# A change to a kernel

A Trainium2 kernel in Tile for eight cores. Each change is traced through the code before it is run; then its result is given, and at the end why.

## The inputs

From the reference program:

~~~python
kernel_name = 'mk_flamingo_gated_d1_seqx_r8_1c1614'
~~~

The reference program's inputs, by name, type and shape, before any split over the cores:

~~~text
x: bfloat16 [64, 128, 128]
ctx_512: bfloat16 [64, 77, 64]
g_xattn: bfloat16 [1]
g_ffn: bfloat16 [1]
L0_xattn_Wq: bfloat16 [128, 128]
L0_xattn_bq: bfloat16 [128]
L0_xattn_Wk: bfloat16 [64, 128]
L0_xattn_bk: bfloat16 [128]
L0_xattn_Wv: bfloat16 [64, 128]
L0_xattn_bv: bfloat16 [128]
L0_xattn_Wo: bfloat16 [128, 128]
L0_xattn_bo: bfloat16 [128]
L0_ffn_Wg: bfloat16 [128, 8]
L0_ffn_bg: bfloat16 [8]
L0_ffn_W1: bfloat16 [8, 128, 512]
L0_ffn_b1: bfloat16 [8, 512]
L0_ffn_W2: bfloat16 [8, 512, 128]
L0_ffn_b2: bfloat16 [8, 128]
~~~

## The kernel

This version passes the check below. Lines that stand in the diff are not repeated here, as marked.

~~~python
import numpy as np
import ml_dtypes
from concourse import mybir
AF = mybir.ActivationFunctionType
# ... lines 5 to 10 stand in the diff
def input_shard_spec():
    ax = ("core_a", "core_b", "hbm")
    return {"x": (ax, None, None), "ctx_512": (ax, None, None)}
def _consts():
    c = np.zeros((128, 196), np.float32)
    c[:, :128] = np.eye(128)
    on = np.zeros((128, 20, 3), np.float32)
    for u in range(20):
        t = u % 5
        for r in range(128):
            row = 128 * t + r
            if row < 8 * KV:
                on[r, u, row // KV - HB[t]] = 1.0
    c[:, 128:188] = on.reshape(128, 60)
    for p in range(128):
        c[p, 188 + (p // 8) % 8] = 1.0
    return c.astype(ml_dtypes.bfloat16)
def _head_rows():
    c = np.zeros((16, 2, 640), np.float32)
    for hf in range(2):
# ... lines 31 to 36 stand in the diff
    ET = mybir.EngineType
    AX = mybir.AxisListType
    out = outs[0]
    x, ctx = ins["x"], ins["ctx_512"]
    from contextlib import ExitStack
    with ExitStack() as es:
        cp = es.enter_context(tc.sbuf_pool(name="cp", bufs=1))
        wp = es.enter_context(tc.sbuf_pool(name="wp", bufs=2))
        big = es.enter_context(tc.psum_pool(name="big", bufs=2))
        yps = es.enter_context(tc.psum_pool(name="yps", bufs=2))
        mps = es.enter_context(tc.psum_pool(name="mps", bufs=2))
        cst = cp.tile([128, 196], BF, name="cst")
        ctab = nc.inline_tensor(_consts(), name="ctab")
        htab = nc.inline_tensor(_head_rows(), name="htab")
        hneg = cp.tile([16, 2, 640], BF, name="hneg")
        xs = [cp.tile([128, 2, 128], BF, name=f"xs{g}") for g in range(4)]
        xv = x[:, :, :].rearrange("(g b) t d -> g (b t) d", g=4)
        cx = cp.tile([KV, 8, 64], BF, name="cx")
        wq = cp.tile([128, 128], BF, name="wq")
        wk = cp.tile([64, 128], BF, name="wk")
        wv = cp.tile([64, 128], BF, name="wv")
        wo = cp.tile([128, 128], BF, name="wo")
        bqk = cp.tile([128, 2], BF, name="bqk")
        bvc = cp.tile([128, 1], BF, name="bvc")
        gts = cp.tile([128, 2], BF, name="gts")
        bor = cp.tile([1, 128], BF, name="bor")
        wg = cp.tile([128, 8], BF, name="wg")
        wgb = cp.tile([128, 8], BF, name="wgb")
        wgp = cp.tile([128, 8], BF, name="wgp")
        b2s = cp.tile([8, 128], BF, name="b2s")
        w1 = cp.tile([128, 8, 512], BF, name="w1")
        w1b = cp.tile([128, 8, 512], BF, name="w1b")
        w1p = cp.tile([128, 8, 512], BF, name="w1p")
        w2 = cp.tile([128, 8, 4, 128], BF, name="w2")
        mK = cp.tile([128, 8, KV], BF, name="mK")
        ident = cst[:, 0:128]
        oV = cst[:, 128:188].rearrange("p (u j) -> p u j", u=20)
        xn = [cp.tile([128, 2, 128], BF, name=f"xn{g}") for g in range(4)]
        x2n = [cp.tile([128, 2, 128], BF, name=f"x2n{g}") for g in range(4)]
        kbd = [cp.tile([128, 2, 640], BF, name=f"kbd{g}") for g in range(4)]
        vbd = [cp.tile([128, 20, 3, 9], BF, name=f"vbd{g}") for g in range(4)]
        nhalf = cp.tile([128, 4], F32, name="nhalf")
        ones = cp.tile([128, 1], F32, name="ones")
        onr = cp.tile([1, 128], BF, name="onr")
        flg = cp.tile([128, 4], F32, name="flg")
        bad = cp.tile([1, 1], mybir.dt.int32, name="bad")
        W1 = ins["L0_ffn_W1"][:, :, :].rearrange("e d f -> d e f")
        W2 = ins["L0_ffn_W2"][:, :, :].rearrange("e (p c) d -> p e c d", c=4)
        def xload(g, eng):
# ... lines 86 to 377 stand in the diff
                    every[g][:], o[g][:].rearrange("p j d -> p (j d)"), remote_sem=cc.sems[0], repeat="R p f -> S p R f"
                )
                cc.wait_inc(cc.sems[0], 16, acquire=[every[g][:]])
# ... lines 381 to 415 stand in the diff
~~~

## The check

Each version is built for the chip and then run in the instruction-level simulator with its race detector on. The run must end, and the outputs must be finite and agree with the reference within bounds. A version can fail by a data race, a semaphore race, a deadlock, NaN or inf, wrong values, a read of memory that it has not written, or a refusal by the build. The simulator fills memory that was never written with NaN and refuses most reads of bytes that still belong to an earlier tile. Tile gives a tile its slot at its first write; tiles of one tag take their slots in the order in which the code first writes them, while other ready work may be reordered; a deadlock over slots is found when the kernel is built.

## Change 1, to the kernel above

~~~diff
--- before.py
+++ after.py
@@ -5,6 +5,7 @@
 AL = mybir.AluOpType
 BF = mybir.dt.bfloat16
 F32 = mybir.dt.float32
+LAT = {"T": 230, "V": 140, "S": 200, "G": 170, "D": 0}
 HB = (0, 1, 3, 4, 5)
 NT = 5
 KV = 77
@@ -31,6 +32,130 @@
         for r in range(8 * KV):
             c[8 * hf + r // KV, hf, r] = -1.0
     return c.astype(ml_dtypes.bfloat16)
+class Lazy:
+    def __init__(self, pool, shape, dtype, name, tag=None, bufs=None):
+        self.args = (pool, shape, dtype, name, tag, bufs)
+        self.tag = tag or name
+        self.bufs = bufs
+        self.t = None
+    def __getitem__(self, k):
+        if self.t is None:
+            pool, shape, dtype, name, tag, bufs = self.args
+            self.t = pool.tile(shape, dtype, name=name, tag=self.tag, bufs=self.bufs)
+        return self.t[k]
+class Plan:
+    def __init__(self, tc, engines):
+        self.tc, self.engines = tc, engines
+        self.free = {k: 0.0 for k in engines}
+        self.done = {}
+        self.ring = {}
+        self.ops = []
+        self.direct = False
+    def op(self, engs, fn, r=(), w=(), pr=0.0):
+        if self.direct:
+            fn(self.engines[engs[0][0]])
+            return
+        self.ops.append(dict(engs=engs, fn=fn, r=list(r), w=list(w), pr=pr, i=len(self.ops)))
+    def build(self):
+        lastw, readers, users = {}, {}, {}
+        for o in self.ops:
+            deps = set()
+            for k in o["r"]:
+                if k in lastw:
+                    deps.add(lastw[k])
+                readers.setdefault(k, []).append(o["i"])
+            for k in o["w"]:
+                if k in lastw:
+                    deps.add(lastw[k])
+                for q in readers.get(k, ()):
+                    if q != o["i"]:
+                        deps.add(q)
+                lastw[k] = o["i"]
+                readers[k] = []
+            deps.discard(o["i"])
+            o["deps"] = deps
+            o["lz"] = []
+            for k in o["r"] + o["w"]:
+                z = k[0] if isinstance(k, tuple) else k
+                if isinstance(z, Lazy):
+                    users.setdefault(z, []).append(o["i"])
+                    if z not in o["lz"]:
+                        o["lz"].append(z)
+        self.users = users
+        tail = [0.0] * len(self.ops)
+        for o in reversed(self.ops):
+            t = tail[o["i"]] + o["engs"][0][1] + LAT[o["engs"][0][0]]
+            tail[o["i"]] = t
+            for d in o["deps"]:
+                tail[d] = max(tail[d], t)
+        for o in self.ops:
+            o["key"] = tail[o["i"]] + o["pr"]
+    def run(self, avail, slack=90.0):
+        self.build()
+        ops, fin, eng_of = self.ops, {}, {}
+        pending = set(range(len(ops)))
+        order = []
+        given = {}
+        def slot_time(z):
+            ring = self.ring.setdefault(z.tag, [])
+            if z in given or len(ring) < z.bufs:
+                return 0.0
+            old = ring[-z.bufs]
+            t = 0.0
+            for u in self.users.get(old, ()):
+                if u not in fin:
+                    return None
+                t = max(t, fin[u] + LAT[eng_of[u]])
+            return t
+        while pending:
+            best = {}
+            for i in pending:
+                o = ops[i]
+                if any(d not in fin for d in o["deps"]):
+                    continue
+                t0, ok = 0.0, True
+                for z in o["lz"]:
+                    s = slot_time(z)
+                    if s is None:
+                        ok = False
+                        break
+                    t0 = max(t0, s)
+                if not ok:
+                    continue
+                for k in o["r"] + o["w"]:
+                    t0 = max(t0, avail.get(k, 0.0))
+                pick = None
+                for e, c in o["engs"]:
+                    st = max(t0, self.free[e])
+                    for d in o["deps"]:
+                        l = LAT[eng_of[d]]
+                        if eng_of[d] == e:
+                            l = 0 if e == "T" else (130 if e == "V" else 60)
+                        st = max(st, fin[d] + l)
+                    if pick is None or st + c < pick[0] + pick[2]:
+                        pick = (st, e, c)
+                best.setdefault(pick[1], []).append((pick[0], -o["key"], i, pick[2]))
+            assert best, "no op can be placed"
+            e = min(best, key=lambda q: min(best[q])[0])
+            s0 = min(best[e])[0]
+            st, _, i, c = min((b for b in best[e] if b[0] <= s0 + slack), key=lambda b: (b[1], b[0]))
+            fin[i] = st + c
+            eng_of[i] = e
+            self.free[e] = st + c
+            for z in ops[i]["lz"]:
+                if z not in given:
+                    given[z] = True
+                    self.ring.setdefault(z.tag, []).append(z)
+            pending.discard(i)
+            order.append((i, e))
+        for i, e in order:
+            ops[i]["fn"](self.engines[e])
+        self.end = dict(self.free)
+        self.log = [(round(fin[i] ), e, i) for i, e in order]
+        self.ops = []
+        self.ring = {}
+def mm(*ns):
+    return sum(max(27.0, 0.515 * n + 1) for n in ns)
 def kernel(tc, ins, outs):
     nc = tc.nc
     V, S, G, T = nc.vector, nc.scalar, nc.gpsimd, nc.tensor
@@ -86,292 +211,360 @@
             eng.dma_start(out=xs[g][:], in_=xv[g].rearrange("(p j) d -> p j d", j=2))
         def col(dst, n, eng):
             eng.dma_start(out=dst, in_=ins[n][:].unsqueeze(1))
-        A, B = nc.sync, nc.scalar
+        A = nc.sync
         xload(0, A)
-        B.dma_start(out=cst[:], in_=ctab[:, :])
+        A.dma_start(out=cst[:], in_=ctab[:, :])
         A.dma_start(out=cx[:], in_=ctx[:, :, :].rearrange("b k c -> k b c"))
         A.dma_start(out=wk[:], in_=ins["L0_xattn_Wk"][:, :])
-        B.dma_start(out=wq[:], in_=ins["L0_xattn_Wq"][:, :])
+        A.dma_start(out=wq[:], in_=ins["L0_xattn_Wq"][:, :])
+        col(bqk[:, 1:2], "L0_xattn_bk", A)
         col(bqk[:, 0:1], "L0_xattn_bq", A)
-        col(bqk[:, 1:2], "L0_xattn_bk", A)
-        B.dma_start(out=wv[:], in_=ins["L0_xattn_Wv"][:, :])
+        A.dma_start(out=wv[:], in_=ins["L0_xattn_Wv"][:, :])
         xload(1, A)
-        A.dma_start(out=wo[:], in_=ins["L0_xattn_Wo"][:, :])
         A.dma_start(out=gts[:, 0:1], in_=ins["g_xattn"][:].partition_broadcast(128))
         A.dma_start(out=gts[:, 1:2], in_=ins["g_ffn"][:].partition_broadcast(128))
+        A.dma_start(out=wo[:], in_=ins["L0_xattn_Wo"][:, :])
+        col(bvc[:], "L0_xattn_bv", A)
+        A.dma_start(out=bor[:], in_=ins["L0_xattn_bo"][:].unsqueeze(0))
         xload(2, A)
         xload(3, A)
-        col(bvc[:], "L0_xattn_bv", A)
-        A.dma_start(out=bor[:], in_=ins["L0_xattn_bo"][:].unsqueeze(0))
         A.dma_start(out=w1p[127:128, :, :], in_=ins["L0_ffn_b1"][:, :].unsqueeze(0))
-        A.dma_start(out=wgp[127:128, :], in_=ins["L0_ffn_bg"][:].unsqueeze(0))
-        A.dma_start(out=wg[:], in_=ins["L0_ffn_Wg"][:, :])
-        A.dma_start(out=wgb[:], in_=ins["L0_ffn_Wg"][127, :].partition_broadcast(128))
         for e0 in (0, 4):
             es_ = slice(e0, e0 + 4)
             A.dma_start(out=w1[:, es_, :], in_=W1[:, es_, :])
             A.dma_start(out=w1b[:, es_, :], in_=ins["L0_ffn_W1"][es_, 127, :].partition_broadcast(128))
             A.dma_start(out=w2[:, es_, :, :], in_=W2[:, es_, :, :])
+            if e0 == 0:
+                A.dma_start(out=wgp[127:128, :], in_=ins["L0_ffn_bg"][:].unsqueeze(0))
+                A.dma_start(out=wg[:], in_=ins["L0_ffn_Wg"][:, :])
+                A.dma_start(out=wgb[:], in_=ins["L0_ffn_Wg"][127, :].partition_broadcast(128))
         A.dma_start(out=b2s[:], in_=ins["L0_ffn_b2"][:, :])
         A.dma_start(out=hneg[:], in_=htab[:, :, :])
-        V.memset(nhalf[:], -0.5)
-        V.memset(ones[:], 1.0)
-        V.memset(onr[:], 1.0)
+        pl = Plan(tc, {"T": T, "V": V, "S": S, "G": G})
+        op = pl.op
+        def W(shape, dtype, name, bufs=4):
+            return Lazy(wp, shape, dtype, name, bufs=bufs)
+        def M(shape, dtype, name):
+            return Lazy(mps, shape, dtype, name, tag="m", bufs=2)
+        def Y(shape, dtype, name):
+            return Lazy(yps, shape, dtype, name, tag="y", bufs=2)
+        def Big(shape, dtype, name):
+            return Lazy(big, shape, dtype, name, tag="b", bufs=2)
         tg = cp.tile([128, 2], F32, name="tg")
         bqf = cp.tile([128, 2], F32, name="bqf")
         wog = cp.tile([128, 128], BF, name="wog")
         bog = cp.tile([1, 128], BF, name="bog")
-        for g in range(4):
-            G.memset(x2n[g][:, :, 127:128], 1.0)
-            G.memset(kbd[g][:, :, 616:640], 0.0)
-        G.tensor_copy(mK[:], cst[:, 188:196].unsqueeze(2).to_broadcast([128, 8, KV]))
-        for g in range(4):
-            G.tensor_copy(vbd[g][:, :, :, 8], oV)
         ctR = cp.tile([64, 8, 3, KV], BF, name="ctR")
+        qT = [cp.tile([128, 2, 2, 64], BF, name=f"qT{g}") for g in range(4)]
+        x2 = [cp.tile([128, 2, 128], F32, name=f"x2{g}") for g in range(4)]
+        x2T = [cp.tile([128, 2, 128], BF, name=f"x2T{g}") for g in range(4)]
+        wgt = [cp.tile([128, 2, 8], F32, name=f"wgt{g}") for g in range(4)]
+        acc0 = [cp.tile([128, 2, 128], F32, name=f"acc{g}") for g in range(4)]
+        every = [cp.tile([128, 8, 256], BF, name=f"every{g}") for g in range(4)]
+        o = [cp.tile([128, 2, 128], BF, name=f"o{g}") for g in range(4)]
+        ov = out[:, :, :].rearrange("(r g b) t d -> g r (b t) d", r=8, g=4)
+        def BIAS(g):
+            return 9000.0 * (3 - g)
+        def small_consts():
+            op([("V", 20)], lambda e: e.memset(nhalf[:], -0.5), w=["nhalf"], pr=9e4)
+            op([("S", 75)], lambda e: e.activation(tg[:], nhalf[:, 0:2], AF.Tanh), r=["nhalf"], w=["tg"], pr=9e4)
+            op([("V", 20)], lambda e: e.memset(ones[:], 1.0), w=["ones"], pr=9e4)
+            op([("V", 140)], lambda e: e.memset(onr[:], 1.0), w=["onr"], pr=9e4)
+            for g in range(4):
+                op([("G", 40)], lambda e, g=g: e.memset(x2n[g][:, :, 127:128], 1.0), w=[("x2n1", g)], pr=9e4)
+                op([("G", 70)], lambda e, g=g: e.memset(kbd[g][:, :, 616:640], 0.0), w=[("kbdz", g)], pr=9e4)
+            op([("G", 640)], lambda e: e.tensor_copy(mK[:], cst[:, 188:196].unsqueeze(2).to_broadcast([128, 8, KV])),
+               r=["cst"], w=["mK"], pr=9e4)
+            for g in range(4):
+                op([("G", 270)], lambda e, g=g: e.tensor_copy(vbd[g][:, :, :, 8], oV), r=["cst"], w=[("vbd1", g)], pr=BIAS(g))
+            op([("V", 70)], lambda e: e.tensor_copy(bqf[:], bqk[:]), r=["bqk"], w=["bqf"], pr=9e4)
         def context(q):
-            pt = mps.tile([64, 4, 80], BF, tag="m", name="pctx")
-            for i in range(4):
-                T.transpose(pt[:, i, 0:KV], cx[:, 4 * q + i, :], ident[0:KV, 0:KV])
+            pt = M([64, 4, 80], BF, "pctx")
             b = slice(4 * q, 4 * q + 4)
-            V.tensor_copy(ctR[:, b, 0, :], pt[:, :, 0:KV])
-            S.copy(ctR[:, b, 1:3, :], pt[:, :, 0:KV].unsqueeze(2).to_broadcast([64, 4, 2, KV]))
-        def layernorm(src, dst, ncol, eng):
-            st = wp.tile([128, 2, 6], F32, name="st")
-            mv = wp.tile([128, 2, 2], F32, name="mv")
-            ve = wp.tile([128, 2], F32, name="ve")
-            rs = wp.tile([128, 2], F32, name="rs")
-            for j in range(2):
-                V.bn_stats(st[:, j, :], src[:, j, :])
-                V.bn_aggr(mv[:, j, :], st[:, j, :])
-            V.tensor_scalar(ve[:], mv[:, :, 1], 1e-5, None, op0=AL.add)
-            G.tensor_tensor(rs[:], ve[:], nhalf[:, 0:2], AL.pow)
-            for j in range(2):
-                eng.tensor_scalar(
+            pr = BIAS(2 * q)
+            def tr(e):
+                for i in range(4):
+                    e.transpose(pt[:, i, 0:KV], cx[:, 4 * q + i, :], ident[0:KV, 0:KV])
+            op([("T", mm(80, 80, 80, 80))], tr, r=["cx", "cst"], w=[pt], pr=pr)
+            op([("V", 225)], lambda e: e.tensor_copy(ctR[:, b, 0, :], pt[:, :, 0:KV]), r=[pt], w=[("c0", q)], pr=pr)
+            if q == 0:
+                op([("S", 564)], lambda e: e.copy(
+                    ctR[:, b, 1:3, :], pt[:, :, 0:KV].unsqueeze(2).to_broadcast([64, 4, 2, KV])),
+                    r=[pt], w=[("c1", q)], pr=pr)
+            else:
+                for rr in (1, 2):
+                    op([("G", 420)], lambda e, rr=rr: e.tensor_copy(ctR[:, b, rr, :], ctR[:, b, 0, :]),
+                       r=[("c0", q)], w=[("c1", q)], pr=pr)
+        def layernorm(src, ks, dst, kd, ncol, eng, pr):
+            st = W([128, 2, 6], F32, "st")
+            mv = W([128, 2, 2], F32, "mv")
+            ve = W([128, 2], F32, "ve")
+            rs = W([128, 2], F32, "rs")
+            for j in range(2):
+                op([("V", 202)], lambda e, j=j: e.bn_stats(st[:, j, :], src[:, j, :]), r=ks(j), w=[(st, j)], pr=pr)
+            for j in range(2):
+                op([("V", 75)], lambda e, j=j: e.bn_aggr(mv[:, j, :], st[:, j, :]), r=[(st, j)], w=[(mv, j)], pr=pr)
+            op([("V", 70)], lambda e: e.tensor_scalar(ve[:], mv[:, :, 1], 1e-5, None, op0=AL.add),
+               r=[(mv, 0), (mv, 1)], w=[ve], pr=pr)
+            op([("G", 664)], lambda e: e.tensor_tensor(rs[:], ve[:], nhalf[:, 0:2], AL.pow), r=[ve, "nhalf"], w=[rs], pr=pr + 2000)
+            for j in range(2):
+                op(eng, lambda e, j=j: e.tensor_scalar(
                     dst[:, j, 0:ncol], src[:, j, 0:ncol], mv[:, j, 0:1], rs[:, j : j + 1],
-                    op0=AL.subtract, op1=AL.mult,
-                )
-        def transpose_pair(src, dst):
-            pt = mps.tile([128, 2, 128], BF, tag="m", name="ptr")
-            for j in range(2):
-                T.transpose(pt[:, j, :], src[:, j, :], ident)
-            V.tensor_copy(dst, pt[:])
-        qT = {}
+                    op0=AL.subtract, op1=AL.mult), r=ks(j) + [rs, (mv, j)], w=[kd(j)], pr=pr)
         def prep(g):
-            layernorm(xs[g], xn[g], 128, V if g == 0 else G)
-            if g % 2 == 0:
-                context(g // 2)
-            if g == 0:
-                V.tensor_copy(bqf[:], bqk[:])
-            pk = mps.tile([128, 2, KV], F32, tag="m", name="pk")
-            T.matmul(pk[:], wk[:], ctR[:, 2 * g : 2 * g + 2, 0, :], start=True, stop=True)
-            kT = wp.tile([128, 2, KV], BF, name="kT")
-            V.tensor_scalar(kT[:], pk[:], bqf[:, 1:2], None, op0=AL.add)
+            pr = BIAS(g)
+            q = g // 2
+            layernorm(xs[g], lambda j: [f"xs{g}"], xn[g], lambda j: ("xn", g, j), 128, [("V", 223)], pr)
+            pk = M([128, 2, KV], F32, "pk")
+            op([("T", mm(154))], lambda e: e.matmul(pk[:], wk[:], ctR[:, 2 * g : 2 * g + 2, 0, :], start=True, stop=True),
+               r=["wk", ("c0", q)], w=[pk], pr=pr)
+            kT = W([128, 2, KV], BF, "kT")
+            op([("V", 285)], lambda e: e.tensor_scalar(kT[:], pk[:], bqf[:, 1:2], None, op0=AL.add),
+               r=[pk, "bqf"], w=[kT], pr=pr)
             for b in range(2):
-                (V if g < 2 else G).tensor_tensor(
+                op([("V", 390)] if g < 2 else [("G", 1303)], lambda e, b=b: e.tensor_tensor(
                     kbd[g][:, b, 0:616].rearrange("p (h k) -> p h k", h=8),
-                    mK[:], kT[:, b, :].unsqueeze(1).to_broadcast([128, 8, KV]), AL.mult,
-                )
-            xT = wp.tile([128, 2, 128], BF, name="xT")
-            transpose_pair(xn[g], xT[:])
-            pq = mps.tile([128, 2, 2, 64], F32, tag="m", name="pq")
-            T.matmul(pq[:].rearrange("p j b c -> p (j b c)"), wq[:], xT[:].rearrange("p j c -> p (j c)"), start=True, stop=True)
-            qT[g] = cp.tile([128, 2, 2, 64], BF, name=f"qT{g}")
-            S.activation(
-                qT[g][:].rearrange("p b j c -> p j b c"), pq[:], AF.Identity, bias=bqf[:, 0:1]
-            )
-            pv = yps.tile([128, 20, 24], F32, tag="y", name="pv")
-            for b in range(2):
+                    mK[:], kT[:, b, :].unsqueeze(1).to_broadcast([128, 8, KV]), AL.mult),
+                    r=[kT, "mK", ("kbdz", g)], w=[("kbd", g, b)], pr=pr)
+            xT = W([128, 2, 128], BF, "xT")
+            pt = M([128, 2, 128], BF, "ptr")
+            for j in range(2):
+                op([("T", mm(128))], lambda e, j=j: e.transpose(pt[:, j, :], xn[g][:, j, :], ident),
+                   r=["cst", ("xn", g, j)], w=[(pt, j)], pr=pr)
+            op([("V", 198)], lambda e: e.tensor_copy(xT[:], pt[:]), r=[(pt, 0), (pt, 1)], w=[xT], pr=pr)
+            pq = M([128, 2, 2, 64], F32, "pq")
+            op([("T", mm(256))], lambda e: e.matmul(
+                pq[:].rearrange("p j b c -> p (j b c)"), wq[:], xT[:].rearrange("p j c -> p (j c)"), start=True, stop=True),
+                r=["wq", xT], w=[pq], pr=pr)
+            def addq(e):
+                dst = qT[g][:].rearrange("p b j c -> p j b c")
+                if e is S:
+                    e.activation(dst, pq[:], AF.Identity, bias=bqf[:, 0:1])
+                else:
+                    e.tensor_scalar(dst, pq[:], bqf[:, 0:1], None, op0=AL.add)
+            op([("S", 358)] if g < 1 else [("V", 392)], addq, r=[pq, "bqf"], w=[("qT", g)], pr=pr)
+            pv = Y([128, 20, 24], F32, "pv")
+            def vmm(e, b):
                 cr = ctR[:, 2 * g + b, :, :].rearrange("p r k -> p (r k)")
                 for hf in range(2):
                     for t in range(NT):
                         k0 = (128 * t) % KV
                         c0 = (8 * hf + HB[t]) * 8
-                        T.matmul(
+                        e.matmul(
                             pv[:, (b * 2 + hf) * 5 + t, :], cr[:, k0 : k0 + 128], wv[:, c0 : c0 + 24],
                             start=True, stop=True,
                         )
-            V.tensor_tensor(
+            for b in range(2):
+                op([("T", 300)], lambda e, b=b: vmm(e, b), r=["wv", ("c0", q), ("c1", q)], w=[(pv, b)], pr=pr)
+            op([("V", 569)], lambda e: e.tensor_tensor(
                 vbd[g][:, :, :, 0:8], pv[:].rearrange("p u (j d) -> p u j d", j=3),
-                oV.unsqueeze(3).to_broadcast([128, 20, 3, 8]), AL.mult,
-            )
+                oV.unsqueeze(3).to_broadcast([128, 20, 3, 8]), AL.mult),
+                r=["cst", (pv, 0), (pv, 1)], w=[("vbd", g)], pr=pr)
         def late_consts():
-            S.activation(tg[:], gts[:], AF.Tanh)
-            pb = mps.tile([1, 128], F32, tag="m", name="pb")
-            T.matmul(pb[:], bvc[:], wo[:], start=True, stop=True)
-            bo1 = wp.tile([1, 128], F32, name="bo1")
-            V.tensor_tensor(bo1[:], pb[:], bor[:], AL.add)
-            V.tensor_scalar(bog[:], bo1[:], tg[0:1, 0:1], None, op0=AL.mult)
-            V.tensor_scalar(wog[:], wo[:], tg[:, 0:1], None, op0=AL.mult)
-            V.tensor_tensor(wgp[0:127, :], wg[0:127, :], wgb[0:127, :], AL.subtract)
-        def ffn_consts():
-            for e in range(8):
-                (V if e < 3 else G).tensor_tensor(w1p[0:127, e, :], w1[0:127, e, :], w1b[0:127, e, :], AL.subtract)
+            pr = BIAS(0)
+            op([("S", 75)], lambda e: e.activation(tg[:], gts[:], AF.Tanh), r=["gts"], w=["tg"], pr=pr)
+            pb = M([1, 128], F32, "pb")
+            op([("T", 70)], lambda e: e.matmul(pb[:], bvc[:], wo[:], start=True, stop=True), r=["bvc", "wo"], w=[pb], pr=pr)
+            bo1 = W([1, 128], F32, "bo1")
+            op([("V", 202)], lambda e: e.tensor_tensor(bo1[:], pb[:], bor[:], AL.add), r=[pb, "bor"], w=[bo1], pr=pr)
+            op([("V", 196)], lambda e: e.tensor_scalar(bog[:], bo1[:], tg[0:1, 0:1], None, op0=AL.mult), r=[bo1, "tg"], w=["bog"], pr=pr)
+            op([("V", 163)], lambda e: e.tensor_scalar(wog[:], wo[:], tg[:, 0:1], None, op0=AL.mult), r=["wo", "tg"], w=["wog"], pr=pr)
+            op([("V", 73)], lambda e: e.tensor_tensor(wgp[0:127, :], wg[0:127, :], wgb[0:127, :], AL.subtract),
+               r=["wg"], w=["wgp"], pr=pr)
+            for x in range(8):
+                op([("V", 335), ("G", 1105)], lambda e, x=x: e.tensor_tensor(
+                    w1p[0:127, x, :], w1[0:127, x, :], w1b[0:127, x, :], AL.subtract),
+                    r=[("w1", x)], w=[("w1p", x)], pr=-1000 * x)
         UN = ((0, 4), (4, 8), (8, 10))
-        x2 = [cp.tile([128, 2, 128], F32, name=f"x2{g}") for g in range(4)]
-        x2T = [cp.tile([128, 2, 128], BF, name=f"x2T{g}") for g in range(4)]
-        wgt = [cp.tile([128, 2, 8], F32, name=f"wgt{g}") for g in range(4)]
-        acc0 = [cp.tile([128, 2, 128], F32, name=f"acc{g}") for g in range(4)]
-        lastexp = []
         def true_max(g):
             mT = wp.tile([16, 2, 128], BF, name="mT")
             for b in range(2):
-                mm = wp.tile([128, 16], BF, name="mm")
+                mx = wp.tile([128, 16], BF, name="mm")
                 for hf in range(2):
                     sl = slice(64 * hf, 64 * hf + 64)
-                    pm = big.tile([128, 2, 512], F32, tag="b", name="pm")
+                    pm = big.tile([128, 2, 512], F32, tag="b", bufs=2, name="pm")
                     for q in range(2):
                         T.matmul(
                             pm[:, q, 0:308], qT[g][sl, b, :, :].rearrange("p j c -> p (j c)"),
                             kbd[g][sl, b, 308 * q : 308 * q + 308], start=True, stop=True,
                         )
                     V.tensor_reduce(
-                        mm[:, 8 * hf : 8 * hf + 8].rearrange("p (q h) -> p q h", q=2),
+                        mx[:, 8 * hf : 8 * hf + 8].rearrange("p (q h) -> p q h", q=2),
                         pm[:, :, 0:308].rearrange("p q (h k) -> p q h k", h=4), AX.X, AL.max,
                     )
-                pt = mps.tile([16, 128], BF, tag="m", name="pmt")
-                T.transpose(pt[:], mm[:], ident)
+                pt = mps.tile([16, 128], BF, tag="m", bufs=2, name="pmt")
+                T.transpose(pt[:], mx[:], ident)
                 V.tensor_copy(mT[:, b, :], pt[:])
             return mT
         def attn(g, safe):
+            pr = BIAS(g)
             mT = true_max(g) if safe else None
             P = []
-            for lo, hi in UN:
+            for u, (lo, hi) in enumerate(UN):
                 n = hi - lo
-                ps = big.tile([128, 2, 4, 128], F32, tag="b", name="ps")
-                for i in range(n):
-                    b, t = divmod(lo + i, 5)
-                    for hf in range(2):
-                        sl = slice(64 * hf, 64 * hf + 64)
-                        T.matmul(
-                            ps[:, hf, i, :], kbd[g][sl, b, 128 * t : 128 * t + 128],
-                            qT[g][sl, b, :, :].rearrange("p j c -> p (j c)"), start=True, stop=not safe,
-                        )
-                        if safe:
-                            T.matmul(
-                                ps[:, hf, i, :], hneg[:, hf, 128 * t : 128 * t + 128], mT[:, b, :],
-                                start=False, stop=True,
+                ps = Big([128, 2, 4, 128], F32, "ps")
+                def scores(e, lo=lo, n=n, ps=ps):
+                    for i in range(n):
+                        b, t = divmod(lo + i, 5)
+                        for hf in range(2):
+                            sl = slice(64 * hf, 64 * hf + 64)
+                            e.matmul(
+                                ps[:, hf, i, :], kbd[g][sl, b, 128 * t : 128 * t + 128],
+                                qT[g][sl, b, :, :].rearrange("p j c -> p (j c)"), start=True, stop=not safe,
                             )
-                pe = wp.tile([128, 2, 4, 128], BF, name="pe", bufs=5)
-                ex = S.activation(pe[:, :, 0:n, :], ps[:, :, 0:n, :], AF.Exp, scale=float(1 / np.sqrt(8.0)))
+                            if safe:
+                                e.matmul(
+                                    ps[:, hf, i, :], hneg[:, hf, 128 * t : 128 * t + 128], mT[:, b, :],
+                                    start=False, stop=True,
+                                )
+                bs = sorted({(lo + i) // 5 for i in range(n)})
+                op([("T", n * 80)], scores, r=[("qT", g)] + [("kbd", g, b) for b in bs], w=[ps, "scores"], pr=pr)
+                pe = W([128, 2, 4, 128], BF, "pe", bufs=6)
+                op([("S", 50 + 0.833 * 256 * n)], lambda e, n=n, ps=ps, pe=pe: e.activation(
+                    pe[:, :, 0:n, :], ps[:, :, 0:n, :], AF.Exp, scale=float(1 / np.sqrt(8.0))),
+                    r=[ps], w=[pe, "table"], pr=pr)
                 P.append(pe)
-            if not safe:
-                lastexp.append(ex)
-            po = yps.tile([128, 2, 16, 9], F32, tag="y", name="po")
-            for b in range(2):
+            po = Y([128, 2, 16, 9], F32, "po")
+            def av(e, b):
                 k = 0
                 for t in range(NT):
                     for hf in range(2):
                         u = b * 5 + t
                         h0 = 8 * hf + HB[t]
-                        T.matmul(
+                        e.matmul(
                             po[:, b, h0 : h0 + 3, :], P[u // 4][:, hf, u % 4, :],
                             vbd[g][:, (b * 2 + hf) * 5 + t, :, :], start=(k == 0), stop=(k == 9),
                             skip_group_check=True,
                         )
                         k += 1
-            zr = wp.tile([128, 2, 16], F32, name="zr")
-            V.reciprocal(zr[:], po[:, :, :, 8])
-            A = wp.tile([128, 2, 16, 8], BF, name="A")
-            V.tensor_tensor(
-                A[:], po[:, :, :, 0:8], zr[:].unsqueeze(3).to_broadcast([128, 2, 16, 8]), AL.mult
-            )
+            for b in range(2):
+                op([("T", 310)], lambda e, b=b: av(e, b), r=[P[b], P[b + 1], ("vbd", g), ("vbd1", g)], w=[(po, b)], pr=pr)
+            zr = W([128, 2, 16], F32, "zr")
+            op([("V", 265)], lambda e: e.reciprocal(zr[:], po[:, :, :, 8]), r=[(po, 0), (po, 1)], w=[zr], pr=pr)
+            A = W([128, 2, 16, 8], BF, "A")
+            op([("V", 335)], lambda e: e.tensor_tensor(
+                A[:], po[:, :, :, 0:8], zr[:].unsqueeze(3).to_broadcast([128, 2, 16, 8]), AL.mult),
+                r=[(po, 0), (po, 1), zr], w=[A], pr=pr)
             if not safe:
-                zc = wp.tile([128, 2, 16], F32, name="zc")
-                zb = wp.tile([128, 2, 16], F32, name="zb")
-                V.tensor_scalar(zc[:], po[:, :, :, 8], 1e-30, 1e30, op0=AL.max, op1=AL.min)
-                V.scalar_tensor_tensor(
-                    zb[:], zc[:], 1.0, po[:, :, :, 8], op0=AL.mult, op1=AL.not_equal,
-                    accum_out=flg[:, g : g + 1],
-                )
-            pt = mps.tile([128, 2, 2, 64], BF, tag="m", name="pat")
-            for b in range(2):
-                T.transpose(pt[:, b, :, :].rearrange("p j c -> p (j c)"), A[:, b, :, :].rearrange("p h d -> p (h d)"), ident)
-            AT = wp.tile([128, 2, 2, 64], BF, name="AT")
-            V.tensor_copy(AT[:], pt[:].rearrange("p b j c -> p j b c"))
-            pw = mps.tile([128, 2, 128], F32, tag="m", name="pw")
-            for j in range(2):
-                T.matmul(pw[:, j, :], AT[:, j, :, :].rearrange("p b c -> p (b c)"), wog[:], start=True, stop=False)
-                T.matmul(pw[:, j, :], onr[:], bog[:], start=False, stop=True)
-            V.tensor_tensor(x2[g][:], pw[:], xs[g][:], AL.add)
-            layernorm(x2[g], x2n[g], 127, V)
-            transpose_pair(x2n[g], x2T[g][:])
+                zc = W([128, 2, 16], F32, "zc")
+                zb = W([128, 2, 16], F32, "zb")
+                op([("V", 98)], lambda e: e.tensor_scalar(zc[:], po[:, :, :, 8], 1e-30, 1e30, op0=AL.max, op1=AL.min),
+                   r=[(po, 0), (po, 1)], w=[zc], pr=pr)
+                op([("V", 102)], lambda e: e.scalar_tensor_tensor(
+                    zb[:], zc[:], 1.0, po[:, :, :, 8], op0=AL.mult, op1=AL.not_equal, accum_out=flg[:, g : g + 1]),
+                    r=[(po, 0), (po, 1), zc], w=[zb, ("flg", g)], pr=pr)
+            pt = M([128, 2, 2, 64], BF, "pat")
+            def at(e):
+                for b in range(2):
+                    e.transpose(pt[:, b, :, :].rearrange("p j c -> p (j c)"), A[:, b, :, :].rearrange("p h d -> p (h d)"), ident)
+            op([("T", mm(128, 128))], at, r=[A], w=[pt], pr=pr)
+            AT = W([128, 2, 2, 64], BF, "AT")
+            op([("V", 198)], lambda e: e.tensor_copy(AT[:], pt[:].rearrange("p b j c -> p j b c")), r=[pt], w=[AT], pr=pr)
+            pw = M([128, 2, 128], F32, "pw")
+            def proj(e):
+                for j in range(2):
+                    e.matmul(pw[:, j, :], AT[:, j, :, :].rearrange("p b c -> p (b c)"), wog[:], start=True, stop=False)
+                    e.matmul(pw[:, j, :], onr[:], bog[:], start=False, stop=True)
+            op([("T", mm(128, 128, 128, 128))], proj, r=[AT, "wog", "bog", "onr"], w=[pw], pr=pr)
+            op([("V", 335)], lambda e: e.tensor_tensor(x2[g][:], pw[:], xs[g][:], AL.add), r=[pw, f"xs{g}"], w=[("x2", g)], pr=pr)
+            layernorm(x2[g], lambda j: [("x2", g)], x2n[g], lambda j: ("x2n", g, j), 127, [("V", 256)], pr)
+            pt2 = M([128, 2, 128], BF, "ptr2")
+            for j in range(2):
+                op([("T", mm(128))], lambda e, j=j: e.transpose(pt2[:, j, :], x2n[g][:, j, :], ident),
+                   r=["cst", ("x2n", g, j), ("x2n1", g)], w=[(pt2, j)], pr=pr)
+            op([("V", 198)], lambda e: e.tensor_copy(x2T[g][:], pt2[:]), r=[(pt2, 0), (pt2, 1)], w=[("x2T", g)], pr=pr)
         def gate(g):
-            pl = mps.tile([128, 2, 8], F32, tag="m", name="pl")
-            for j in range(2):
-                T.matmul(pl[:, j, :], x2T[g][:, j, :], wgp[:], start=True, stop=True)
-            mx = wp.tile([128, 2, 8], F32, name="mx")
-            dl = wp.tile([128, 2, 8], F32, name="dl")
-            th = wp.tile([128, 2, 8], F32, name="th")
-            dn = wp.tile([128, 2, 8], F32, name="dn")
-            E = wp.tile([128, 2, 8], F32, name="E")
-            EM = wp.tile([128, 2, 8], F32, name="EM")
-            sm = wp.tile([128, 2], F32, name="sm")
-            s2 = wp.tile([128, 2], F32, name="s2")
-            den = wp.tile([128, 2], F32, name="den")
-            for j in range(2):
-                V.max(mx[:, j, :], pl[:, j, :])
-            V.tensor_tensor(dl[:], pl[:], mx[:, :, 0:1].to_broadcast([128, 2, 8]), AL.subtract)
-            S.activation(th[:], dl[:], AF.Tanh, scale=0.5)
-            G.tensor_scalar(dn[:], th[:], -1.0, 1.0, op0=AL.mult, op1=AL.add)
-            V.reciprocal(dn[:], dn[:])
-            for j in range(2):
-                V.scalar_tensor_tensor(
+            pr = BIAS(g) - 4000
+            plg = M([128, 2, 8], F32, "plg")
+            def lg(e):
+                for j in range(2):
+                    e.matmul(plg[:, j, :], x2T[g][:, j, :], wgp[:], start=True, stop=True)
+            op([("T", 60)], lg, r=[("x2T", g), "wgp"], w=[plg], pr=pr)
+            mx = W([128, 2, 8], F32, "mx")
+            lo = W([128, 2, 8], F32, "lo")
+            dl = W([128, 2, 8], F32, "dl")
+            th = W([128, 2, 8], F32, "th")
+            dn = W([128, 2, 8], F32, "dn")
+            E = W([128, 2, 8], F32, "E")
+            EM = W([128, 2, 8], F32, "EM")
+            sm = W([128, 2], F32, "sm")
+            s2 = W([128, 2], F32, "s2")
+            den = W([128, 2], F32, "den")
+            op([("V", 75)], lambda e: e.tensor_copy(lo[:], plg[:]), r=[plg], w=[lo], pr=pr)
+            for j in range(2):
+                op([("V", 73)], lambda e, j=j: e.max(mx[:, j, :], lo[:, j, :]), r=[lo], w=[(mx, j)], pr=pr)
+            op([("V", 85)], lambda e: e.tensor_tensor(dl[:], lo[:], mx[:, :, 0:1].to_broadcast([128, 2, 8]), AL.subtract),
+               r=[lo, (mx, 0), (mx, 1)], w=[dl], pr=pr)
+            op([("S", 80)], lambda e: e.activation(th[:], dl[:], AF.Tanh, scale=0.5), r=[dl], w=[th], pr=pr)
+            op([("V", 75)], lambda e: e.tensor_scalar(dn[:], th[:], -1.0, 1.0, op0=AL.mult, op1=AL.add), r=[th], w=[dn], pr=pr)
+            op([("V", 170)], lambda e: e.reciprocal(dn[:], dn[:]), r=[dn], w=[dn], pr=pr)
+            for j in range(2):
+                op([("V", 85)], lambda e, j=j: e.scalar_tensor_tensor(
                     E[:, j, :], th[:, j, :], 1.0, dn[:, j, :], op0=AL.add, op1=AL.mult,
-                    accum_out=sm[:, j : j + 1],
-                )
-                V.scalar_tensor_tensor(
-                    EM[:, j, :], pl[:, j, :], mx[:, j, 1:2], E[:, j, :], op0=AL.is_ge, op1=AL.mult,
-                    accum_out=s2[:, j : j + 1],
-                )
-            V.scalar_tensor_tensor(den[:], sm[:], 1e-8, s2[:], op0=AL.mult, op1=AL.add)
-            V.reciprocal(den[:], den[:])
-            V.tensor_scalar(den[:], den[:], tg[:, 1:2], None, op0=AL.mult)
-            V.tensor_tensor(wgt[g][:], EM[:], den[:].unsqueeze(2).to_broadcast([128, 2, 8]), AL.mult)
-            wb = wp.tile([128, 2, 8], BF, name="wb")
-            G.tensor_copy(wb[:], wgt[g][:])
-            pwt = mps.tile([8, 2, 128], BF, tag="m", name="pwt")
-            for j in range(2):
-                T.transpose(pwt[:, j, :], wb[:, j, :], ident)
-            wT = wp.tile([8, 2, 128], BF, name="wT")
-            V.tensor_copy(wT[:], pwt[:])
-            pb2 = mps.tile([128, 2, 128], F32, tag="m", name="pb2")
-            for j in range(2):
-                T.matmul(pb2[:, j, :], wT[:, j, :], b2s[:], start=True, stop=True)
-            V.tensor_tensor(acc0[g][:], pb2[:], x2[g][:], AL.add)
-        every = [cp.tile([128, 8, 256], BF, name=f"every{g}") for g in range(4)]
-        o = [cp.tile([128, 2, 128], BF, name=f"o{g}") for g in range(4)]
-        ov = out[:, :, :].rearrange("(r g b) t d -> g r (b t) d", r=8, g=4)
+                    accum_out=sm[:, j : j + 1]), r=[th, dn], w=[(E, j), (sm, j)], pr=pr)
+            for j in range(2):
+                op([("V", 135)], lambda e, j=j: e.scalar_tensor_tensor(
+                    EM[:, j, :], lo[:, j, :], mx[:, j, 1:2], E[:, j, :], op0=AL.is_ge, op1=AL.mult,
+                    accum_out=s2[:, j : j + 1]), r=[lo, (mx, j), (E, j)], w=[(EM, j), (s2, j)], pr=pr)
+            op([("V", 71)], lambda e: e.scalar_tensor_tensor(den[:], sm[:], 1e-8, s2[:], op0=AL.mult, op1=AL.add),
+               r=[(sm, 0), (sm, 1), (s2, 0), (s2, 1)], w=[den], pr=pr)
+            op([("V", 81)], lambda e: e.reciprocal(den[:], den[:]), r=[den], w=[den], pr=pr)
+            op([("V", 130)], lambda e: e.tensor_scalar(den[:], den[:], tg[:, 1:2], None, op0=AL.mult), r=[den, "tg"], w=[den], pr=pr)
+            op([("V", 85)], lambda e: e.tensor_tensor(wgt[g][:], EM[:], den[:].unsqueeze(2).to_broadcast([128, 2, 8]), AL.mult),
+               r=[(EM, 0), (EM, 1), den], w=[("wgt", g)], pr=pr)
+            wb = W([128, 2, 8], BF, "wb")
+            op([("V", 77)], lambda e: e.tensor_copy(wb[:], wgt[g][:]), r=[("wgt", g)], w=[wb], pr=pr)
+            pwt = M([8, 2, 128], BF, "pwt")
+            def wtr(e):
+                for j in range(2):
+                    e.transpose(pwt[:, j, :], wb[:, j, :], ident)
+            op([("T", mm(128, 128))], wtr, r=[wb], w=[pwt], pr=pr)
+            wT = W([8, 2, 128], BF, "wT")
+            op([("V", 198)], lambda e: e.tensor_copy(wT[:], pwt[:]), r=[pwt], w=[wT], pr=pr)
+            pb2 = M([128, 2, 128], F32, "pb2")
+            def bb(e):
+                for j in range(2):
+                    e.matmul(pb2[:, j, :], wT[:, j, :], b2s[:], start=True, stop=True)
+            op([("T", mm(128, 128))], bb, r=[wT, "b2s"], w=[pb2], pr=pr)
+            op([("V", 335)], lambda e: e.tensor_tensor(acc0[g][:], pb2[:], x2[g][:], AL.add),
+               r=[pb2, ("x2", g)], w=[("acc", g, 0), ("acc", g, 1)], pr=pr)
         def ffn(g):
+            pr = BIAS(g) - 6000
             acc = acc0[g]
-            H, Y = {}, {}
-            def up(e):
-                ph = big.tile([128, 4, 256], F32, tag="b", name="ph")
-                for c in range(4):
-                    T.matmul(
-                        ph[:, c, :], w1p[:, e, c::4], x2T[g][:].rearrange("p j c -> p (j c)"),
-                        start=True, stop=True,
-                    )
-                H[e] = wp.tile([128, 4, 256], BF, name="h", bufs=3)
-                S.activation(H[e][:], ph[:], AF.Gelu_apprx_tanh)
-            def down(e):
-                if e % 2 == 0:
-                    Y[0] = yps.tile([128, 2, 2, 128], F32, tag="y", name="py")
-                py, ei = Y[0], e % 2
-                for j in range(2):
+            H, YY = {}, {}
+            def up(x):
+                ph = Big([128, 4, 256], F32, "ph")
+                def u(e):
                     for c in range(4):
-                        T.matmul(
-                            py[:, ei, j, :], H[e][:, c, 128 * j : 128 * j + 128], w2[:, e, c, :],
+                        e.matmul(
+                            ph[:, c, :], w1p[:, x, c::4], x2T[g][:].rearrange("p j c -> p (j c)"),
+                            start=True, stop=True,
+                        )
+                op([("T", mm(256, 256, 256, 256))], u, r=[("x2T", g), ("w1p", x), "b1", "scores"], w=[ph], pr=pr)
+                h = H[x] = W([128, 4, 256], BF, "h", bufs=4)
+                op([("S", 904)], lambda e: e.activation(h[:], ph[:], AF.Gelu_apprx_tanh), r=[ph, "table"], w=[h], pr=pr)
+            def down(x):
+                if x % 2 == 0:
+                    YY[0] = Y([128, 2, 2, 128], F32, "py")
+                py, ei, h = YY[0], x % 2, H[x]
+                def d(e, j):
+                    for c in range(4):
+                        e.matmul(
+                            py[:, ei, j, :], h[:, c, 128 * j : 128 * j + 128], w2[:, x, c, :],
                             start=(c == 0), stop=(c == 3),
                         )
-                    V.scalar_tensor_tensor(
-                        (o[g] if e == 7 else acc)[:, j, :], py[:, ei, j, :], wgt[g][:, j, e : e + 1], acc[:, j, :],
-                        op0=AL.mult, op1=AL.add,
-                    )
+                for j in range(2):
+                    op([("T", mm(128, 128, 128, 128))], lambda e, j=j: d(e, j), r=[h, ("w2", x)], w=[(py, ei, j)], pr=pr)
+                for j in range(2):
+                    dst, kd = (o[g], ("o", g, j)) if x == 7 else (acc, ("acc", g, j))
+                    op([("V", 263)], lambda e, j=j, dst=dst: e.scalar_tensor_tensor(
+                        dst[:, j, :], py[:, ei, j, :], wgt[g][:, j, x : x + 1], acc[:, j, :],
+                        op0=AL.mult, op1=AL.add), r=[(py, ei, j), ("wgt", g), ("acc", g, j)], w=[kd], pr=pr)
             up(0)
-            for e in range(8):
-                if e < 7:
-                    up(e + 1)
-                down(e)
+            for x in range(8):
+                if x < 7:
+                    up(x + 1)
+                down(x)
         def send(g):
             with tc.collective(replica_groups=[list(range(8))], shared_outs=[every[g][:]], sems=1) as cc:
                 cc.remote_dma_broadcast_einops(
@@ -381,35 +574,51 @@
             nc.sync.dma_start(
                 out=ov[g].rearrange("r (p j) d -> p r (j d)", j=2), in_=every[g][:]
             )
+        avail = {"xs0": 2100, "cst": 2450, "cx": 2900, "wk": 3200, "wq": 3500, "bqk": 4250, "wv": 4600, "xs1": 4950,
+                 "gts": 5600, "wo": 6000, "bvc": 6350, "bor": 6700, "xs2": 7100, "xs3": 7500, "b1": 7800,
+                 "wg": 13500, "b2s": 18000}
+        for x in range(8):
+            avail[("w1", x)] = 11500 if x < 4 else 17000
+            avail[("w2", x)] = 13500 if x < 4 else 19000
+        engs = (ET.PE, ET.Activation, ET.DVE, ET.Pool)
+        small_consts()
+        context(0)
         prep(0)
         prep(1)
+        attn(0, False)
+        attn(1, False)
+        context(1)
+        prep(2)
+        prep(3)
         late_consts()
-        ffn_consts()
-        attn(0, False)
-        prep(2)
-        attn(1, False)
-        prep(3)
         attn(2, False)
         attn(3, False)
         for g in range(4):
             gate(g)
-        with tc.issue_after(lastexp[-1].ins):
-            ffn(0)
-            ffn(1)
-        pf = mps.tile([1, 4], F32, tag="m", name="pf")
+        ffn(0)
+        ffn(1)
+        with tc.manual_schedule(engines=set(engs)):
+            pl.run(avail)
+        print("PLAN1", pl.end)
+        pf = mps.tile([1, 4], F32, tag="m", bufs=2, name="pf")
         T.matmul(pf[:], ones[:], flg[:], start=True, stop=True)
         V.tensor_reduce(bad[:], pf[:], AX.X, AL.max)
-        engs = (ET.PE, ET.Activation, ET.DVE, ET.Pool)
         rv = nc.values_load(bad[:], engines=engs, min_val=0, max_val=128 * 32)
+        pl.direct = True
         with tc.If(rv > 0):
             for g in range(4):
                 attn(g, True)
                 gate(g)
             ffn(0)
             ffn(1)
+        pl.direct = False
         send(0)
         send(1)
-        ffn(2)
-        send(2)
-        ffn(3)
-        send(3)
+        with tc.manual_schedule(engines=set(engs)):
+            ffn(2)
+            pl.run({})
+            send(2)
+            ffn(3)
+            pl.run({})
+            send(3)
+        print("PLAN2", pl.end)
~~~

### Trace

1. Diff inventory, in order.
 - `LAT` is a new latency table.
 - `Lazy` (a tile made at its first indexing), `Plan` (a host-side list scheduler: `op`, `build`, `run`) and `mm` (a cost sum) are new.
 - All input DMAs move to `nc.sync` and are reordered. The buffers are unchanged.
 - `W`, `M`, `Y`, `Big` make Lazy tiles: `wp` at 4 slots, tag `m` at 2, `y` at 2, `b` at 2. `qT`, `x2`, `every`, `o` and others move up.
 - The memsets, `mK`, `vbd` column 8 and `bqf` become `small_consts`.
 - `context`, `layernorm`, `prep`, `late_consts`, `attn`, `gate`, `ffn` become `op` calls with read and write keys. `late_consts` absorbs `ffn_consts`. `pe` gets 6 slots and `h` 4.
 - The main order changes: `attn(0)` and `attn(1)` now come before `late_consts()`. `run` emits inside `tc.manual_schedule`.
 - The tail runs `ffn(2)` and `ffn(3)` as two further plans.

2. What order does `run` guarantee? `build` walks `self.ops` in registration order. A read takes a dependency only on `if k in lastw: deps.add(lastw[k])`, so only on a write registered earlier. A write takes dependencies on every earlier reader: `for q in readers.get(k, ())`. In `run` an op is eligible only when all its `deps` are in `fin`. Registration order therefore fixes the direction of each edge between two ops sharing a key.

3. Constants from `small_consts` are registered first. `nhalf`, `ones`, `onr`, `mK`, `("kbdz", g)`, `("vbd1", g)` and `bqf` have their writers before all uses. The first `tg` write is a tanh of `nhalf`, which loads a table early; the second is in `late_consts`. For `cst`, `cx`, `wk`, `wq` and `xs0`, the DMAs are traced before the plan, so an absent `lastw` is harmless there. Closed for these.

4. Are any non-DMA keys read before their writer is registered? The calls are `small_consts(); context(0); prep(0); prep(1); attn(0); attn(1); context(1); prep(2); prep(3); late_consts(); attn(2)...`.
 - `prep(0)` and `prep(1)` use `q = g // 2 = 0`, so `("c0", 0)` and `("c1", 0)` come from `context(0)`. Good.
 - `prep(2)` and `prep(3)` use q = 1, after `context(1)`. Good.
 - `attn(0)` reads `("qT",0)`, `("kbd",0,b)`, `("vbd",0)`, `("vbd1",0)`, all from `prep(0)` or `small_consts`. Good.
 - `attn(0)` then registers `proj` with `r=[AT, "wog", "bog", "onr"]`. The only writers of `wog` and `bog` are in `late_consts`: `e.tensor_scalar(wog[:], wo[:], tg[:, 0:1], ...)` with `w=["wog"]`, and the same for `bog`. These are registered later.

5. Following `wog` by hand. At `proj` of g = 0, `"wog"` is not in `lastw`, so no dependency is added; `readers["wog"]` becomes [proj0]. `proj` of g = 1 makes it [proj0, proj1]. At the `late_consts` write, `lastw` is still empty, but `readers["wog"]` gives deps {proj0, proj1, ...}. So `wog` cannot be placed until proj0 and proj1 are in `fin`. The emitted order is proj0, proj1, then the write of `wog`, for every cost value. `bog` behaves the same.

6. Could anything else fill those bytes? `wog = cp.tile([128, 128], BF, name="wog")` and `bog` come from the `bufs=1` pool. No printed DMA or memset names either one. The old code called `late_consts()` before `attn(0, False)`; that is the removed ordering. `avail` holds no `wog`, and it changes only estimated times.
 The elementary accesses are `e.matmul(pw[:, j, :], AT..., wog[:], start=True, stop=False)` and `e.matmul(pw[:, j, :], onr[:], bog[:], ...)`. Both read a moving operand with no earlier write in program order, and Tile's dependencies follow the traced accesses, so it would see the later write as a write after a read.

7. Might Tile move the write of `wog` forward? Its tracker would record the read first and hold the write behind it. Reordering concerns ready work, and the write is not ready before the reads. This does not save it.

8. Does the plan fail earlier, at `assert best, "no op can be placed"`?
 - `ps` writes chain through the key `"scores"` and exps through `"table"`, so `pe` is taken in group order. With 6 slots, the first `pe` of `attn(2)` waits for `av` of group 0, which needs only a `y` slot and `vbd`.
 - `y` slots held by `pv` are freed by the `vbd` op, which needs only `cst`. `py` slots wait on `gate` of the same group, and `gate` takes no `y` slot.
 - `m` tiles are each evacuated by one V, S or G op into a 4-slot `W` tile or a `cp` tile.
 - `pb` is evacuated into `bo1`, which does not wait on `proj`. `bog` waits on proj1, and proj1 waits on nothing from `late_consts`, so no cycle arises through `wog`.
 No stall is visible.

9. Space and banks. `b` is 2 × 4096 bytes = 4 banks, `y` 2 and `m` 2, so 8 of 8 banks. `pv` has 20 × 24 × 4 = 1920 bytes and `py` 2048, each within one bank. SBUF growth is about 2 to 4 KiB per enlarged large tag on a total far below the limit. No refusal here.

10. Engine legality. The new GpSimd ops read `ctR`, `kT`, `cst`, `w1`, `ve`, all SBUF, so the rule in the Trainium skill's PSUM page that GpSimd cannot touch PSUM is kept. `EM` now reads `lo`, an SBUF copy of `plg`, so no VectorE instruction gains a second PSUM input. Closed.

11. Accumulation in `po`. The groups b = 0 and b = 1 share a bank. Each `av` call issues its ten matmuls together, so one group ends before the other's `start` clears bits, and cleared bits leave the finished data alone, as the Trainium skill's PSUM page states. Closed.

12. Other order-sensitive keys. `wgp` and `("w1p", x)` are read only in `gate` and `ffn`, registered after `late_consts`. `den` reads `tg` there too, so it gets the gates' tanh. In the tail, the second plan starts after the first has traced everything, so its empty dependency sets leave Tile to order. In the `tc.If` branch `direct` calls `fn` at once, after `wog` exists. All close.

13. Weighing. One fault stands and it holds on every schedule: `proj` for groups 0 and 1 reads `wog` and `bog` before their only writers. The simulator would meet a read of never-written bytes at `proj` of group 0. NaN is the form it takes if the read itself goes unreported, and a refusal by the builder of a tile read with no slot yet is a smaller possibility. The forecast is a read of memory never written.

Verdict before the run: it reads memory that it has not written, or goes out of bounds (chance of passing: 3 in 100).

### Result

The version read memory that it had not written, or went out of bounds.

~~~text
concourse.bass_interp.WorkerFailure: Worker process crashed during simulation: 1 (exit code 1), 2 (exit code 1), 3 (exit code 1), 4 (exit code 1), 5 (exit code 1), 6 (exit code 1), 7 (exit code 1), 8 (exit code 1)
Worker 1 raised RuntimeError: Attempt to read data for sbuf tensor wog_184 (id: 53) accessed memory that's uninitialized
(The other workers' errors are in this exception's `raised`, and on stderr.)
~~~

## Trying a fix

Step 5 of the trace found this fault: the message's tensor `wog_184` is the `cp` tile `wog`, which `proj` of groups 0 and 1 reads before the op with `w=["wog"]`. `bog` has the same slip. A repair must register both writers before `attn(0, False)`; moving the one `late_consts()` call does so.

~~~diff
--- before.py
+++ after.py
@@ -586,4 +586,5 @@
         prep(0)
         prep(1)
+        late_consts()
         attn(0, False)
         attn(1, False)
@@ -591,5 +592,4 @@
         prep(2)
         prep(3)
-        late_consts()
         attn(2, False)
         attn(3, False)
~~~

With the writers in `lastw`, each `proj` depends on `wog` and `bog`, and `run` emits those writes first. `pb` needs one `m` slot and leaves it through `bo1`, which waits on no attention op, so no cycle forms. No tile or byte is added. What remains is a fault that the crash hid, in the planned order, the conditional branch or the collectives inside `tc.manual_schedule`; none is visible in the printed lines. Chance of passing: 85 in 100.

The patched version passed the check.

The run confirms that registering both writers before their readers suffices in this check. It tested no hunk alone, and the patched version was not run on a chip. The patch cures the fault: the moved ops share keys only with `proj`, `gate`, `ffn` and the first write of `tg` in `small_consts`, and the new edges are those into the first two `proj` ops. The try's "must" is too strict: the writers need only be registered before the `proj` op of group 0, which lies inside `attn(0, False)`. These groups give up projecting before `wo`, `gts`, `bvc` and `bor` have been used. The printed code shows no further place to mend.

## Why change 1 failed

`build` gives a read a dependency only when `if k in lastw`, so a writer registered after its reader is turned into a write that waits for the read, whatever the costs. The passing kernel called `late_consts()` before `attn(0, False)`, and that call order was what protected these reads. A chip would be harmed too (not run): groups 0 and 1 would project with whatever bytes lay in `wog` and `bog`.

The trace in hindsight. Steps 4 and 5 decided it, and the result names the tile they followed.
Step 2, "on every earlier reader": `readers[k] = []` after each write, so a write depends only on readers since the last write, plus that write.
Step 8, "each evacuated by one V, S or G op": no G op reads an `m` tile, and `pctx` at q = 0 is read by two, V and S.
Step 9, "about 2 to 4 KiB per enlarged large tag": `pe` goes from 5 to 6 and `h` from 3 to 4, one 2048-byte tile each, so 2 KiB.
Step 5, "The emitted order is proj0, proj1": no key orders the two `proj` ops against each other; only their place before the write of `wog` holds for every cost value.
Step 8, "which needs only `cst`": the `vbd` op also reads `(pv, 0)` and `(pv, 1)`, and `av` also reads its `pe` tiles and `("vbd1", g)`.
Step 10, "The new GpSimd ops read": only the copies within `ctR` are new to GpSimd for certain; the listed reads of `kT`, `cst` and `ve` were there before. `mK`, `nhalf` and `w1b` are read as well, all SBUF, so the conclusion stands.
Step 12, "its empty dependency sets": ops within one plan still take edges from each other; only the edges across plans are missing.
None of these touches the cause. Step 8's claim of no stall is borne out: the failing version and the patched version both reached simulation, so `assert best` did not fire in any plan and no deadlock over slots was found.

To carry over. When straight-line code becomes a scheduler that derives edges from registration order, check for each key that is not filled before the plan that a writer is registered before its first reader. If the only writer is registered later, it becomes a write that waits for the read.
